# A change to a kernel

A Trainium2 kernel in raw Bass. Each change is traced through the code before it is run; then its result is given, and at the end why.

## The inputs

From the reference program:

~~~python
kernel_name = 'mk_early_fusion_d2_tok_img768_r4_2fb372'
~~~

The reference program's inputs, by name, type and shape:

~~~text
x: float32 [32, 96, 96, 3]
txt: float32 [32, 77, 192]
L0_tok_gamma: float32 [3840]
L0_tok_beta: float32 [3840]
L0_tok_W: float32 [3840, 192]
L0_tok_b: float32 [192]
L0_attn_w_qkv: float32 [576, 192]
L0_attn_w_proj: float32 [192, 192]
L0_attn_b_proj: float32 [192]
L0_ffn_v_w: float32 [192]
L0_ffn_v_b: float32 []
L0_ffn_gate_w: float32 [192, 8]
L0_ffn_gate_b: float32 [8]
L0_ffn_w1: float32 [8, 192, 768]
L0_ffn_b1: float32 [8, 768]
L0_ffn_w2: float32 [8, 768, 192]
L0_ffn_b2: float32 [8, 192]
L0_ffn_out_w: float32 [2, 192]
L0_ffn_out_b: float32 [192]
L0_ffn_bk_scale: float32 [192]
L1_attn_w_qkv: float32 [576, 192]
L1_attn_w_proj: float32 [192, 192]
L1_attn_b_proj: float32 [192]
L1_ffn_Wr: float32 [192, 8]
L1_ffn_W1: float32 [8, 192, 768]
L1_ffn_b1: float32 [8, 768]
L1_ffn_W2: float32 [8, 768, 192]
L1_ffn_b2: float32 [8, 192]
~~~

## The kernel

This version passes the check below. Parts that the changes do not touch are left out, as marked.

~~~python
from contextlib import ExitStack
import concourse.bass as bass
from concourse import mybir
F32 = mybir.dt.float32
F32R = mybir.dt.float32r
BF16 = mybir.dt.bfloat16
I32 = mybir.dt.int32
U32 = mybir.dt.uint32
ALU = mybir.AluOpType
ACT = mybir.ActivationFunctionType
AX = mybir.AxisListType
P = 128
S = 32
PATCH, CH, SHIFTS = 16, 3, 5
NPATCH = 36
NTXT = 77
T = NPATCH + NTXT
N = S * T
D = 192
HD = D // 2
HEADS, DH = 12, 16
G, R = 3, 4
E, F = 8, 768
FC = F // P
NF = PATCH * PATCH * SHIFTS * CH
NPIX = PATCH * PATCH * CH + 4 * PATCH * CH
KP = 120
NK = NPIX // KP
NTOK = S * NPATCH // P
TILES = 2 * N // P + E
ROW = 208
EPS_TOK, EPS = 1e-3, 1e-5
V_MAX, FEAT_MAX = 3.0, 10.0
UNUSED = 8192
C_EYE, C_TRI, C_ONE, C_IOTA, C_REV = 0, 128, 256, 384, 512
C_P1 = 640
C_IOT = C_P1 + 1
C_IOB = C_IOT + TILES
C_KEY = C_IOB + S
C_CEIL = C_KEY + E
NCEIL = N // P + 1
C_RST = C_CEIL + NCEIL
C_ALT = C_RST + E * S
C_NHALF = C_ALT + T
C_SEL = C_NHALF + S
C_LOW = C_SEL + S
C_END = C_LOW + 2
FR = 9
FEAT_OPS = 18
CHAIN_PER_TILE = 2
CHAIN_TILES = (T - 1) // CHAIN_PER_TILE
FEAT_TILE = CHAIN_TILES + 2
class Idx:
    def __init__(self, m, c, U, B=None):
        self.m, self.c, self.U, self.B = m, c, U, B or U
    def __add__(self, o):
        return Idx(self.m, self.c + o, self.U, self.B)
    @property
    def val(self):
        return self.c if isinstance(self.m, int) and self.m == 0 else self.U * self.m + self.c
    @property
    def par(self):
        return self.c % self.B
    @property
    def turn(self):
        q = self.c // self.B
        return q if isinstance(self.m, int) and self.m == 0 else self.m * (self.U // self.B) + q
    def live(self, n):
        return not (isinstance(self.m, int) and self.m == 0) or 0 <= self.c < n
    def first(self, n):
        return isinstance(self.m, int) and self.m == 0 and self.c < n
def steps(eng, body, first, last, whole, U, B=None):
    lo = -(-whole[0] // U)
    hi = max(lo, (whole[1] + 1) // U)
    for k in range(first, lo * U):
        body(Idx(0, k, U, B))
    if hi > lo:
        with eng.Fori(lo, hi) as m:
            for u in range(U):
                body(Idx(m, u, U, B))
    for k in range(hi * U, last + 1):
        body(Idx(0, k, U, B))
def fusion_kernel(nc, ins, out):
    with ExitStack() as ctx:
        def sb(name, shape, dt=F32):
            return ctx.enter_context(nc.sbuf_tensor(name, shape, dt))
        def dram(name, shape, dt=F32):
            return nc.dram_tensor(name, shape, dt, kind="Internal").ap()
        sems = {}
        def sem(name):
            if name not in sems:
                sems[name] = ctx.enter_context(nc.semaphore(name))
            return sems[name]
        tok_d = dram("tok_d", (S * NPATCH, D))
        rows_d = [dram(f"rows_d{L}", (N, ROW)) for L in range(2)]
        acc_d = [dram("acc_d", (N, D)), out.rearrange("s t d -> (s t) d")]
        feat_d = dram("feat_d", (FR, N))
        ps = ctx.enter_context(nc.psum_tensor("ps", [P, 8, 512], F32))
        cst = sb("cst", [P, C_END])
# ... lines 100 to 102 left out
        UT = 3
        with ExitStack() as early:
            def tb(name, shape, dt=F32):
                return early.enter_context(nc.sbuf_tensor(name, shape, dt))
# ... lines 107 to 116 left out
            brow = tb("brow", [1, D])
            tokb = tb("tokb", [1, D])
            tbias = tb("tbias", [P, D])
        w1 = sb("w1", [HD + 1, 2, E * F])
        w2 = sb("w2", [P, E * FC, D])
        b2 = sb("b2", [P, E * D])
        wpr = sb("wpr", [HD, 2, D])
        bpr = sb("bpr", [T, D])
        wg = sb("wg", [HD + 1, 2, E + 1])
        lgt = sb("lgt", [T, S * (E + 1)])
        epst = sb("epst", [P, 2])
        def load(q, dst, src, s, n=16):
            q.dma_start(dst, src).then_inc(sem(s), n)
        UA = 4
        bst = [sb(f"bst{i}", [T, 6]) for i in range(2)]
        bs2 = [sb(f"bs2{i}", [T, 6]) for i in range(2)]
        mv1 = [sb(f"mv1{i}", [T, 4]) for i in range(2)]
        mv2 = [sb(f"mv2{i}", [T, 4]) for i in range(2)]
        xn = [sb(f"xn{i}", [T, D]) for i in range(2)]
        hb = [sb(f"hb{i}", [T, D]) for i in range(2)]
        h2 = [sb(f"h2{i}", [T, D]) for i in range(UA)]
        x2 = [sb(f"x2{i}", [T, ROW]) for i in range(UA)]
        x2T = [sb(f"x2T{i}", [HD + 1, 2, T]) for i in range(2)]
        psc = sb("psc", [T, D])
        wprb = sb("wprb", [P, G, D], BF16)
        wraw = sb("wraw", [P, G, D])
        feat = sb("feat", [S, 7, T])
        fea = sb("fea", [S, FR, T], F32R)
        avec = sb("avec", [2 * S, T * 2])
        xy = sb("xy", [2 * S, T * 2])
        cur = [sb(f"cur{i}", [2 * S, 2]) for i in range(2)]
        sqj = sb("sqj", [2 * S, 2])
        nrm = sb("nrm", [2 * S, 2])
        gidx = sb("gidx", [P, TILES], U32)
        sidx = sb("sidx", [P, TILES], U32)
        eti = sb("eti", [1, TILES], I32)
        def tb(name, shape, dt=F32):
            return phase.enter_context(nc.sbuf_tensor(name, shape, dt))
        def ab(name, shape, dt=F32):
            return mid.enter_context(nc.sbuf_tensor(name, shape, dt))
        with ExitStack() as phase:
            H = tb("H", [T, S * D])
            wqh = tb("wqh", [P, 2, 2 * G, P], F32R)
            wql = tb("wql", [P, 2, 2 * G, P], F32R)
            wvh = tb("wvh", [P, 2, D], F32R)
            wvl = tb("wvl", [P, 2, D], F32R)
            wqr = tb("wqr", [P, 2, 2 * G, P])
            wvr = tb("wvr", [P, 2, D])
            xTh = [tb(f"xTh{i}", [P, 2, 2, T], F32R) for i in range(2)]
            xTl = [tb(f"xTl{i}", [P, 2, 2, T], F32R) for i in range(2)]
            with ExitStack() as mid:
                qT = [ab(f"qT{i}", [P, G, 2, T]) for i in range(2)]
                kT = [ab(f"kT{i}", [P, G, 2, T]) for i in range(2)]
                vv = [ab(f"vv{i}", [T, HEADS, 2 * DH]) for i in range(2)]
                avT = ab("avT", [P, G * T])
                mx = ab("mx", [T, HEADS])
                pr = ab("pr", [T, R, G, T])
                pT = ab("pT", [T, R, G, T])
                rs = ab("rs", [T, HEADS])
                on = ab("on", [T, HEADS, DH])
                oT = ab("oT", [HD, 2, T])
            with ExitStack() as mid:
                fT = ab("fT", [FR, N], F32R)
                spw = ab("spw", [FR, D])
                bks = ab("bks", [FR, D])
                spg = ab("spg", [FR, D])
                sph = ab("sph", [FR, D], F32R)
                spl = ab("spl", [FR, D], F32R)
                sps = ab("sps", [FR, D], F32R)
                waq = ab("waq", [HD, 2, 2 * G * P], F32R)
                wav = ab("wav", [HD, 2, D], F32R)
                onesr = ab("onesr", [P, P], F32R)
                wap = ab("wap", [P, G, D])
            with ExitStack() as mid:
                qTb = [ab(f"qTb{i}", [P, G, 2, T], BF16) for i in range(2)]
                kTb = [ab(f"kTb{i}", [P, G, 2, T], BF16) for i in range(2)]
                vb = [ab(f"vb{i}", [T, HEADS, 2 * DH], BF16) for i in range(UA)]
                binq = [ab(f"binq{i}", [T, R, G, T], BF16) for i in range(2)]
                oTb = ab("oTb", [P, G, T], BF16)
                ypr = ab("ypr", [T, D])
        with ExitStack() as phase:
            w1h = tb("w1h", [HD + 1, 2, E * F], F32R)
            with ExitStack() as mid:
                key = ab("key", [T, S, E])
                lg2 = ab("lg2", [T, S, E])
                sel = [ab(f"sel{i}", [T, S, E]) for i in range(2)]
                top = [ab(f"top{i}", [T, S]) for i in range(2)]
                kmx = [ab(f"kmx{i}", [T, S]) for i in range(2)]
                wts = ab("wts", [T, 4, S])
                msk = ab("msk", [T, E, S], BF16)
                incl = ab("incl", [T, E, S])
# ... lines 208 to 213 left out
                CK = 8
# ... lines 215 to 225 left out
            with ExitStack() as mid:
                UM = 4
# ... lines 228 to 241 left out
        left |= dict.fromkeys("m_gi m_si m_yw m_xT m_hT m_hc m_hd m_y m_dn m_xl".split(), TILES)
        left |= dict.fromkeys("m_act m_xc m_up".split(), 2 * TILES) | {"m_sc": 16 * TILES}
        left |= {f"m_g{p}": 16 * len(range(p, TILES, UM)) for p in range(UM)}
        def seen(eng, name, L, count):
            eng.wait_ge(sem(name), count + left[name] if L else count)
        def at(tile, i, n, width=None):
            return tile[:, bass.ds(i.val * n, width or n)]
        nhalf = cst[:, C_NHALF:C_NHALF + 1]
        block = ctx.enter_context(nc.Block())
        TOK = dict(first=-2, last=NTOK - 1, whole=(UT, NTOK - 1 - 2), U=UT)
        def tok_sync(e):
            load(e, cst[:, :], ins["consts"], "consts")
            load(e, gam[:, :, :, :], ins["tok_gb"], "gam_in")
            load(e, tokb[:, :], ins["L0_tok_b"].unsqueeze(0), "gam_in")
            load(e, mult[:, :], ins["mult"], "mult_in")
            for i in range(UT):
                load(e, pix[i][:, :], ins["pixels"][i * P:(i + 1) * P, :], f"pix_in{i}")
            for s in range(SHIFTS):
                load(e, wsh[:, s, :, :], ins["tok_w"][s], f"wsh_in{s}")
            Hv = H[:, :].rearrange("t (s d) -> t s d", d=D)
            load(e, Hv[NPATCH:T], ins["txt"].rearrange("s t d -> t s d"), "h_in0")
            load(e, wqr[:, :, :, :], ins["wqk0"], "w_in0")
            load(e, wvr[:, :, :], ins["wv0"], "w_in0")
            load(e, wpr[:, :, :], ins["wpr0"], "w_in0")
            load(e, bpr[:, :], ins["bpr0"], "w_in0")
            load(e, wg[:, :, :], ins["wg0"], "w_in0")
            def step(k):
                i = k + 5
                if i.c >= UT and i.live(NTOK):
                    e.wait_ge(sem("tk_cen"), i.val - 2)
                    load(e, pix[i.par][:, :], ins["pixels"][bass.ds(i.val * P, P), :], f"pix_in{i.par}")
                i = k
                if i.live(NTOK):
                    e.wait_ge(sem("tk_out"), i.val + 1)
                    load(e, tok_d[bass.ds(i.val * P, P), :], tout[i.par][:, :], f"tok_st{i.par}")
# ... lines 277 to 282 left out
            def step(k):
                i = k + 2
                if i.live(NTOK):
                    mu = tmu[i.par]
                    e.wait_ge(sem("tk_var"), i.val + 1)
                    e.tensor_tensor(mu[:, 2:3], mu[:, 1:2], epst[:, 0:1], ALU.add).then_inc(sem("tk_rs"), 1)
                    e.wait_ge(sem("tk_rs"), 2 * i.val + 1)
                    e.tensor_tensor(mu[:, 3:4], mu[:, 2:3], nhalf, ALU.pow).then_inc(sem("tk_rs"), 1)
# ... lines 291 to 312 left out
            def centre(i):
                mu = tmu[i.par]
                e.wait_ge(sem(f"pix_in{i.par}"), 16 * (i.turn + 1))
                if not i.first(UT):
                    e.wait_ge(sem("tk_T"), i.val - 2)
                e.tensor_tensor_reduce(cen[i.par][:, :], pix[i.par][:, :], mult[:, :], 1.0 / NF, 0.0,
                                       ALU.mult, ALU.add, mu[:, 0:1]).then_inc(sem("tk_mu"), 1)
                e.wait_ge(sem("tk_mu"), i.val + 1)
                e.tensor_scalar(cen[i.par][:, :], pix[i.par][:, :], mu[:, 0:1], None,
                                ALU.subtract).then_inc(sem("tk_cen"), 1)
            def step(k):
                i = k + 2
                if i.live(NTOK):
                    if i.first(1):
                        e.wait_ge(sem("mult_in"), 16)
                    centre(i)
                i = k + 1
                if i.live(NTOK):
                    e.wait_ge(sem("tk_T"), i.val + 1)
                    if not i.first(2):
                        e.wait_ge(sem("tk_mm"), i.val - 1)
                    e.tensor_copy(zT[i.par][:, NK // 2:, :],
                                  ps[0:KP, 2 * i.par + 1, :].rearrange("p (k t) -> p k t", t=P)
                                  ).then_inc(sem("tk_zd"), 1)
                i = k + 2
                if i.live(NTOK):
                    e.wait_ge(sem("tk_sq"), i.val + 1)
                    e.tensor_tensor_reduce(sq[:, :], sq[:, :], mult[:, :], 1.0 / NF, 0.0,
                                           ALU.mult, ALU.add, tmu[i.par][:, 1:2]).then_inc(sem("tk_var"), 1)
                i = k
                if i.live(NTOK):
                    if i.first(1):
                        weights()
                        e.wait_ge(sem("tbias"), 1)
                    e.wait_ge(sem("tk_mm"), i.val + 1)
                    e.wait_ge(sem("tk_rs"), 2 * i.val + 2)
                    if not i.first(UT):
                        e.wait_ge(sem(f"tok_st{i.par}"), 16 * i.turn)
                    e.scalar_tensor_tensor(out=tout[i.par][:, :], in0=ps[:, 6, 0:D], scalar=tmu[i.par][:, 3:4],
                                           in1=tbias[:, :], op0=ALU.mult, op1=ALU.add).then_inc(sem("tk_out"), 1)
            steps(e, step, **TOK)
        def tok_scalar(e):
            def step(k):
                i = k + 2
                if i.live(NTOK):
                    e.wait_ge(sem("tk_cen"), i.val + 1)
                    if not i.first(1):
                        e.wait_ge(sem("tk_var"), i.val)
                    e.activation(sq[:, :], cen[i.par][:, :], ACT.Square).then_inc(sem("tk_sq"), 1)
                i = k + 1
                if i.live(NTOK):
                    e.wait_ge(sem("tk_T"), i.val + 1)
                    if not i.first(2):
                        e.wait_ge(sem("tk_mm"), i.val - 1)
                    e.copy(zT[i.par][:, 0:NK // 2, :],
                           ps[0:KP, 2 * i.par, :].rearrange("p (k t) -> p k t", t=P)).then_inc(sem("tk_za"), 1)
            steps(e, step, **TOK)
        def tok_tensor(e):
            e.wait_ge(sem("consts"), 16)
            def beta():
                e.wait_ge(sem("gam_in"), 32)
                for s in range(SHIFTS):
                    e.wait_ge(sem(f"wsh_in{s}"), 16)
                    for k in range(NK):
                        mm = e.matmul(ps[0:1, 7, 0:D], gam[:, 1, s, k:k + 1], wsh[:, s, k, :],
                                      start=(s == 0 and k == 0), stop=(s == SHIFTS - 1 and k == NK - 1))
                mm.then_inc(sem("beta_w"), 1)
                e.wait_ge(sem("brow"), 1)
                e.matmul(ps[:, 7, 0:D], cst[0:1, C_ONE:C_ONE + P], brow[:, :],
                         start=True, stop=True).then_inc(sem("beta_b"), 1)
            def step(k):
                i = k + 1
                if i.live(NTOK):
                    e.wait_ge(sem("tk_cen"), i.val + 1)
                    if not i.first(2):
                        e.wait_ge(sem("tk_za"), i.val - 1)
                        e.wait_ge(sem("tk_zd"), i.val - 1)
                    for c in range(NK):
                        mm = e.transpose(ps[0:KP, 2 * i.par + c // 4, (c % 4) * P:(c % 4 + 1) * P],
                                         cen[i.par][:, c * KP:(c + 1) * KP], eye)
                    mm.then_inc(sem("tk_T"), 1)
                i = k
                if i.live(NTOK):
                    if i.first(1):
                        beta()
                        e.wait_ge(sem("weff"), SHIFTS * NK)
                    else:
                        e.wait_ge(sem("tk_out"), i.val)
                    e.wait_ge(sem("tk_za"), i.val + 1)
                    e.wait_ge(sem("tk_zd"), i.val + 1)
                    for c in range(NK):
                        mm = e.matmul(ps[:, 6, 0:D], zT[i.par][:, c, :], weff[:, c, :],
                                      start=(c == 0), stop=(c == NK - 1))
                    mm.then_inc(sem("tk_mm"), 1)
            steps(e, step, **TOK)
        AHEAD = (dict(stat=6, x=5, part=3, v=2), dict(stat=7, x=6, part=4, v=4))
        ATT = [dict(first=-AHEAD[L]["stat"], last=S, whole=(4, S - 1 - AHEAD[L]["stat"]), U=UA) for L in range(2)]
        HALVES = (slice(0, R // 2), slice(R // 2, R))
        def att_sync(e, L):
            Hv = H[:, :].rearrange("t (s d) -> t s d", d=D)
            if L == 0:
                for p in range(UT):
                    e.wait_ge(sem(f"tok_st{p}"), 16 * (NTOK // UT))
                load(e, Hv[0:NPATCH], tok_d.rearrange("(s t) d -> t s d", t=NPATCH), "h_in0")
                e.wait_ge(sem("tk_mm"), NTOK)
            else:
                e.wait_ge(sem("feats"), FEAT_OPS)
                load(e, feat_d.rearrange("c (s t) -> s c t", t=T), fea[:, :, :].bitcast(F32), "feat_st")
                seen(e, "m_dn", 0, TILES)
                load(e, wqr[:, :, :, :], ins["wqk1"], "w_in1")
                load(e, wvr[:, :, :], ins["wv1"], "w_in1")
                load(e, wraw[:, :, :], ins["wpr1"], "w_in1")
                load(e, bpr[:, :], ins["bpr1"], "w_in1")
                load(e, wg[:, :, :], ins["wg1"], "w_in1")
                e.wait_ge(sem("m_sc"), 16 * TILES)
                load(e, spw[:, :], ins["spec_w"], "sp_in")
                load(e, bks[:, :], ins["spec_s"], "sp_in")
                e.wait_ge(sem("feat_st"), 16)
                load(e, fT[:, :].bitcast(F32), feat_d, "feat_in")
            load(e, w1[:, :, :], ins[f"w1_{L}"], f"we_in{L}")
            load(e, w2[:, :, :], ins[f"w2_{L}"], f"we_in{L}")
            load(e, b2[:, :], ins[f"b2_{L}"], f"we_in{L}")
            def step(k):
                i = k
                if i.live(S):
                    seen(e, "a_h2", L, i.val + 1)
                    load(e, acc_d[L][bass.ds(i.val * T, T), :], h2[i.par][:, :], f"st_h{i.par}")
                i = k + -1
                if i.live(S):
                    seen(e, "a_x2", L, i.val + 1)
                    load(e, rows_d[L][bass.ds(i.val * T, T), :], x2[i.par][:, :], f"st_x{i.par}")
            steps(e, step, **ATT[L])
        def att_pool(e, L):
            st, xa, pa, va = (AHEAD[L][n_] for n_ in ("stat", "x", "part", "v"))
            if L == 0:
                for p in range(UA):
                    e.memset(x2[p][:, D:ROW], 0.0).then_inc(sem("x2_set"), 1)
                for p in range(2):
                    e.memset(vv[p][:, :, :], 1.0).then_inc(sem("v_set"), 1)
                e.wait_ge(sem("x2_set"), UA)
                for p in range(UA):
                    e.memset(x2[p][:, D:D + 1], 1.0).then_inc(sem("x2_set"), 1)
            else:
# ... lines 456 to 459 left out
            def rstd(m, mv, i):
                seen(e, m, L, i.val + 1)
                e.tensor_tensor(mv[0:T, 2:3], mv[0:T, 1:2], epst[0:T, 1:2], ALU.add).then_inc(sem(m + "r"), 1)
                seen(e, m + "r", L, 2 * i.val + 1)
                e.tensor_tensor(mv[0:T, 3:4], mv[0:T, 2:3], nhalf[0:T], ALU.pow).then_inc(sem(m + "r"), 1)
            def step(k):
                i = k + st
                if i.live(S):
                    rstd("a_mv", mv1[i.par % 2], i)
                i = k + 1
                if i.live(S):
                    seen(e, "a_ln", L, i.val + 1)
                    if not i.first(2):
                        seen(e, "a_h2", L, i.val - 1)
                    e.tensor_tensor(hb[i.par % 2][:, :], at(H, i, D), bpr[:, :], ALU.add).then_inc(sem("a_hb"), 1)
                i = k
                if i.live(S):
                    rstd("a_nv", mv2[i.par % 2], i)
            steps(e, step, **ATT[L])
        def part_view(b):
            return (ps[:, 4, 0:4 * T] if b == 4 else ps[:, 5, 0:2 * T]).rearrange("p (g i t) -> p g i t", i=2, t=T)
        def qk_tile(L, j):
            if L == 0:
                return (qT, kT)[j.c % 2][j.c // 2 % 2]
            return (qTb, kTb)[j.c % 2][j.c // 2 % 2]
        def att_vector(e, L):
# ... lines 486 to 498 left out
            def low(k):
                i = k + xa
                if i.live(S):
                    seen(e, "a_xc", L, i.val + 1)
                    pb = i.c // 2 % 2
                    e.tensor_tensor(xTl[pb][0:HD, :, i.c % 2, :], ps[0:HD, 4, 0:2 * T].rearrange("p (c t) -> p c t", c=2),
                                    xTh[pb][0:HD, :, i.c % 2, :], ALU.subtract).then_inc(sem("a_xl"), 1)
# ... lines 506 to 521 left out
            def step(k):
# ... lines 523 to 533 left out
                i = k + 1
                if i.live(S) and L == 0:
                    for h, rr in enumerate(HALVES):
                        sc = ps[0:T, rr, 0:G * T].rearrange("n r (g m) -> n r g m", g=G)
# ... lines 538 to 577 left out
                j = k + pa
                if j.live(S) and L == 1:
                    seen(e, "a_qm", L, j.val + 1)
                    if not j.first(UA):
                        seen(e, "a_s", L, 2 * (j.val - 2))
                    for b, gs in ((4, slice(0, 2)), (5, slice(2, 3))):
                        e.tensor_scalar(qk_tile(L, j)[:, gs, :, :], part_view(b), 0.0, 0.5,
                                        ALU.is_ge, ALU.subtract).then_inc(sem("a_qc"), 1)
                if L == 1 and k.live(S):
                    e.bn_aggr(mv2[k.par % 2][:, 0:2], bs2[k.par % 2][:, :]).then_inc(sem("a_nv"), 1)
                i = k
                if i.live(S) and L == 0:
                    av = ps[0:T, 6, 0:G * P].rearrange("n (h d) -> n h d", h=HEADS)
                    seen(e, "a_aT", L, i.val + 1)
# ... lines 592 to 597 left out
                i = k + 1
                if i.live(S) and L == 0:
                    seen(e, "a_pt", L, 2 * i.val + 2)
                    e.tensor_copy(pT[:, 2:4, :, :], ps[0:T, 2:4, 0:G * T].rearrange("m r (g n) -> m r g n", g=G)
# ... lines 602 to 607 left out
                if i.live(S):
                    seen(e, "a_g", L, i.val + 1)
                    e.tensor_copy(at(lgt, i, E + 1), ps[0:T, 7, 0:E + 1]).then_inc(sem("a_gc"), 1)
                if L == 0 and k.live(S):
                    e.bn_aggr(mv2[k.par % 2][:, 0:2], bs2[k.par % 2][:, :]).then_inc(sem("a_nv"), 1)
            steps(e, step, **ATT[L])
        def att_scalar(e, L):
# ... lines 615 to 621 left out
            def high(k):
                i = k + xa
                if i.live(S):
                    seen(e, "a_xT", L, i.val + 1)
                    if not i.first(UA):
                        seen(e, "a_v", L, i.val - 2)
                    e.copy(xTh[i.c // 2 % 2][0:HD, :, i.c % 2, :], ps[0:HD, 4, 0:2 * T].rearrange("p (c t) -> p c t", c=2)
                           ).then_inc(sem("a_xc"), 1)
            def step(k):
                def exp(h):
                    i = k + 1
                    if i.live(S) and L == 0:
                        seen(e, "a_sub", L, 2 * i.val + h + 1)
                        e.activation(pr[:, HALVES[h], :, :], pr[:, HALVES[h], :, :], ACT.Exp).then_inc(sem("a_e"), 1)
                exp(0)
                i = k
                if i.live(S):
                    seen(e, "a_av", L, i.val + 1)
                    if L == 0:
                        if not i.first(1):
                            seen(e, "a_aT", L, i.val)
                        e.copy(avT[:, :], ps[:, 6, 0:G * T]).then_inc(sem("a_ac"), 1)
                    else:
                        if not i.first(1):
                            seen(e, "a_pj", L, i.val)
                        e.copy(oTb[:, :, :], ps[:, 6, 0:G * T].rearrange("p (g t) -> p g t", g=G)
                               ).then_inc(sem("a_oc"), 1)
                exp(1)
                if L == 1:
                    high(k)
                i = k + 1
                if i.live(S) and L == 0:
                    seen(e, "a_pt", L, 2 * i.val + 1)
                    e.copy(pT[:, 0:2, :, :], ps[0:T, 0:2, 0:G * T].rearrange("m r (g n) -> m r g n", g=G)
                           ).then_inc(sem("a_pa"), 1)
                j = k + pa
                if j.live(S) and L == 0:
                    seen(e, "a_qm", L, j.val + 1)
                    if not j.first(UA):
                        seen(e, "a_s", L, 2 * (j.val - 2))
                    scale = 1.0 if j.c % 2 else DH ** -0.5
                    for b, gs in ((4, slice(0, 2)), (5, slice(2, 3))):
                        e.mul(qk_tile(L, j)[:, gs, :, :], part_view(b), scale).then_inc(sem("a_qc"), 1)
                i = k
                if i.live(S) and L == 0:
                    seen(e, "a_oT", L, i.val + 1)
                    if not i.first(1):
                        seen(e, "a_pj", L, i.val)
                    e.copy(oT[:, :, :], ps[0:HD, 6, 0:2 * T].rearrange("p (c t) -> p c t", c=2)).then_inc(sem("a_oc"), 1)
                i = k + -1
                if i.live(S):
                    seen(e, "a_x2T", L, i.val + 1)
                    if not i.first(2):
                        seen(e, "a_g", L, i.val - 1)
                    src = ps[:, 7, 0:2 * T].rearrange("p (c t) -> p c t", c=2)
                    e.copy(x2T[i.par % 2][0:HD, 0, :], src[0:HD, 0, :]).then_inc(sem("a_x2c"), 1)
                    e.copy(x2T[i.par % 2][:, 1, :], src[0:HD + 1, 1, :]).then_inc(sem("a_x2c"), 1)
                if L == 0:
                    high(k)
            steps(e, step, **ATT[L])
        def att_tensor(e, L):
# ... lines 683 to 693 left out
            def turn(k, h):
                i = k + 1
                if i.live(S) and L == 0:
                    seen(e, "a_e", L, 2 * i.val + h + 1)
                    for r in range(HALVES[h].start, HALVES[h].stop):
                        for g in range(G):
                            mm = e.transpose(ps[0:T, r, g * T:(g + 1) * T], pr[:, r, g, :], eye[0:T, 0:T])
                    mm.then_inc(sem("a_pt"), 1)
            def turn_x(k):
                i = k + xa
                if i.live(S):
                    seen(e, "a_ln", L, i.val + 1)
                    last = k + (pa - L)
                    if last.live(S):
                        seen(e, "a_qc", L, 2 * last.val + 2)
                    elif not i.first(1):
                        seen(e, "a_xl", L, i.val)
                    e.transpose(ps[0:HD, 4, 0:T], xn[i.par % 2][:, 0:HD], eye[0:T, 0:T])
                    e.transpose(ps[0:HD, 4, T:2 * T], xn[i.par % 2][:, HD:D], eye[0:T, 0:T]).then_inc(sem("a_xT"), 1)
            def turn_x2(k):
                i = k + -1
                if i.live(S):
                    seen(e, "a_x2", L, i.val + 1)
                    if (k + va).live(S):
                        seen(e, "a_vc", L, (k + va).val + 1)
                    elif (k + -2).live(S):
                        seen(e, "a_gc", L, k.val - 1)
                    e.transpose(ps[0:HD, 7, 0:T], x2[i.par][:, 0:HD], eye[0:T, 0:T])
                    e.transpose(ps[0:HD + 1, 7, T:2 * T], x2[i.par][:, HD:D + 1],
                                eye[0:T, 0:T]).then_inc(sem("a_x2T"), 1)
# ... lines 724 to 760 left out
            def project(k):
                i = k
                if i.live(S):
                    seen(e, "a_oc", L, i.val + 1)
                    if L == 0:
                        for c in range(2):
                            mm = e.matmul(ps[0:T, 6, 0:D], oT[:, c, :], wpr[:, c, :], start=(c == 0), stop=(c == 1))
                    else:
                        for g in range(G):
                            mm = e.matmul(ps[0:T, 6, 0:D], oTb[:, g, :], wprb[:, g, :],
                                          start=(g == 0), stop=(g == G - 1))
                    mm.then_inc(sem("a_pj"), 1)
            def step(k):
# ... lines 774 to 797 left out
                if i.live(S):
                    seen(e, "a_xl", L, i.val + 1)
                    if (k + -2).live(S):
                        seen(e, "a_gc", L, k.val - 1)
                    elif not i.first(1):
                        seen(e, "a_vc", L, i.val)
                    n_ = 2 * len(passes)
# ... lines 805 to 813 left out
                i = k
                if i.live(S) and L == 0:
                    seen(e, "a_ac", L, i.val + 1)
                    for g in range(G):
# ... lines 818 to 824 left out
                i = k
                if i.live(S) and L == 0:
                    seen(e, "a_on", L, i.val + 1)
                    o = on[:, :, :].rearrange("n h d -> n (h d)")
# ... lines 829 to 846 left out
        def prepare_scalar(e):
            e.wait_ge(sem("m_sc"), 16 * TILES)
            load(e, H[:, :].rearrange("t (s d) -> t s d", d=D), acc_d[0].rearrange("(s t) d -> t s d", t=T), "h_in1")
            e.wait_ge(sem("w_in1"), 80)
            e.copy(onesr[:, :], cst[:, C_ONE:C_ONE + P]).then_inc(sem("wabs"), 1)
            e.activation(waq[:, :, :], wqr[0:HD, :, :, :].rearrange("p c j o -> p c (j o)"), ACT.Abs).then_inc(sem("wabs"), 1)
            e.activation(wav[:, :, :], wvr[0:HD, :, :], ACT.Abs).then_inc(sem("wabs"), 1)
            e.activation(wap[:, :, :], wraw[:, :, :], ACT.Abs).then_inc(sem("wabs"), 1)
        def prepare_tensor(e):
# ... lines 856 to 868 left out
            e.wait_ge(sem("spg"), 5)
            for i in range(S):
                if i % 2 == 0 and i >= 8:
                    e.wait_ge(sem("sp_add"), i // 2 - 3)
                mm = e.matmul(ps[0:T, 4 + i // 2 % 4, (i % 2) * D:(i % 2 + 1) * D], fT[:, i * T:(i + 1) * T],
                              sps[:, :], start=True, stop=True)
                if i % 2:
                    mm.then_inc(sem("sp_mm"), 1)
        def features(e, part):
            seq = [(0, 6, 11)[part]]
            def chained(ins_):
                seq[0] += 1
                ins_.then_inc(sem("feats"), 1)
                e.wait_ge(sem("feats"), seq[0])
            fw = xy[0:S, :].rearrange("s (t c) -> s t c", c=2)
            av = avec[0:S, :].rearrange("s (t c) -> s t c", c=2)
            bw = ps[0:S, 6, 0:2 * T].rearrange("s (t c) -> s t c", c=2)
            alt = cst[0:S, C_ALT:C_ALT + T]
            e.wait_ge(sem("chain_b"), 1)
            f = [feat[:, j, :] for j in range(7)]
            if part == 0:
                chained(e.tensor_tensor(f[0], fw[:, :, 0], bw[:, ::-1, 0], ALU.add))
                chained(e.tensor_tensor(f[0], f[0], av[:, :, 0], ALU.subtract))
                chained(e.tensor_tensor(f[0], f[0], alt, ALU.mult))
                chained(e.tensor_tensor(f[1], fw[:, :, 1], bw[:, ::-1, 1], ALU.add))
                chained(e.tensor_tensor(f[1], f[1], av[:, :, 1], ALU.subtract))
                chained(e.tensor_tensor(f[2], f[0], f[0], ALU.mult))
            elif part == 1:
                chained(e.tensor_tensor(f[3], f[1], f[1], ALU.mult))
                chained(e.tensor_tensor(f[2], f[2], f[3], ALU.add))
                chained(e.reciprocal(f[4], f[2]))
                chained(e.tensor_tensor(f[5], f[0], f[4], ALU.mult))
                chained(e.scalar_tensor_tensor(out=f[6], in0=f[1], scalar=-1.0, in1=f[4], op0=ALU.mult, op1=ALU.mult))
            else:
                chained(e.tensor_scalar(feat[:, 5:7, :], feat[:, 5:7, :], FEAT_MAX, -FEAT_MAX, ALU.min, ALU.max))
                chained(e.tensor_copy(fea[:, 0:2, :], feat[:, 5:7, :]))
                chained(e.tensor_tensor(fea[:, 3:5, :], feat[:, 5:7, :], fea[:, 0:2, :], ALU.subtract))
                chained(e.tensor_copy(fea[:, 6:8, :], fea[:, 0:2, :]))
                for j, one in ((2, 1.0), (5, 0.0), (8, 1.0)):
                    e.memset(fea[:, j, :].bitcast(F32), one).then_inc(sem("feats"), 1)
        def prepare_vector(e):
            e.wait_ge(sem("sp_in"), 32)
            for n_, ins_ in enumerate((
                    lambda: e.tensor_tensor(spg[:, :], spw[:, :], bks[:, :], ALU.mult),
                    lambda: e.tensor_copy(sph[:, :], spg[:, :]),
                    lambda: e.tensor_tensor(spl[:, :], spg[:, :], sph[:, :], ALU.subtract),
                    lambda: e.tensor_scalar(spl[:, :], spl[:, :], cst[0:FR, C_LOW:C_LOW + 1], None, ALU.mult),
                    lambda: e.scalar_tensor_tensor(out=sps[:, :], in0=sph[:, :], scalar=cst[0:FR, C_LOW + 1:C_LOW + 2],
                                                   in1=spl[:, :], op0=ALU.mult, op1=ALU.add))):
                ins_().then_inc(sem("spg"), 1)
                e.wait_ge(sem("spg"), n_ + 1)
            e.wait_ge(sem("wabs"), 4)
            e.tensor_scalar(wqr[:, :, :, :], wqr[:, :, :, :], 0.0, 0.5, ALU.is_ge, ALU.subtract).then_inc(sem("signs0"), 1)
            e.tensor_scalar(wvr[:, :, :], wvr[:, :, :], 0.0, 0.5, ALU.is_ge, ALU.subtract).then_inc(sem("signs0"), 1)
            e.wait_ge(sem("signs0"), 2)
            e.wait_ge(sem("abs_sum"), 1)
            for c in range(2):
                two = lambda w: w[:, c, :, :].rearrange("p (b j) o -> p b (j o)", b=2)
                e.scalar_tensor_tensor(out=two(wqh), in0=ps[:, 0:2, 0:G * P], scalar=0.0, in1=two(wqr),
                                       op0=ALU.is_gt, op1=ALU.mult).then_inc(sem("signs"), 1)
                e.scalar_tensor_tensor(out=wvh[:, c, :], in0=ps[:, 2, 0:D], scalar=0.0, in1=wvr[:, c, :],
                                       op0=ALU.is_gt, op1=ALU.mult).then_inc(sem("signs"), 1)
            e.tensor_scalar(wprb[:, :, :], wraw[:, :, :], 0.0, 0.5, ALU.is_ge, ALU.subtract).then_inc(sem("signs"), 1)
            e.tensor_scalar(psc[:, :], ps[0:T, 3, 0:D], 4.0 / D, None, ALU.mult).then_inc(sem("psc"), 1)
            e.wait_ge(sem("h_in1"), 16)
            for j in range(S // 2):
                hj = H[:, 2 * j * D:2 * (j + 1) * D]
                e.wait_ge(sem("sp_mm"), j + 1)
                e.tensor_tensor(hj, hj, ps[0:T, 4 + j % 4, 0:2 * D], ALU.add).then_inc(sem("sp_add"), 1)
            e.wait_ge(sem("sp_add"), S // 2)
            e.wait_ge(sem("psc"), 1)
            e.wait_ge(sem("vb_set"), UA)
        KB = 2 * S
        def route_vector(e, L):
            seq = [0]
            def chained(ins_):
                seq[0] += 1
                ins_.then_inc(sem(f"r_dve{L}"), 1)
                e.wait_ge(sem(f"r_dve{L}"), seq[0])
            def bc(x, axis, shape):
                return x.unsqueeze(axis).broadcast_to(shape)
            TSE, TES = [T, S, E], [T, E, S]
# ... lines 951 to 1045 left out
        def route_scalar(e, L):
            seen(e, "r_gap", L, 1)
            e.activation(wts[:, 1, :], wts[:, 0, :], ACT.Exp).then_inc(sem("r_exp"), 1)
        def route_sync(e, L):
            for p in range(UA):
                seen(e, f"st_x{p}", L, 16 * (S // UA))
            e.wait_ge(sem(f"r_dve{L}"), ROUTE_COMB[L])
            load(e, rows_d[L].rearrange("(s t) c -> t s c", t=T)[:, :, D + 1:D + 1 + E], comb[:, :, :], f"comb{L}")
        EXP = dict(first=-2, last=TILES - 1, whole=(4, TILES - 1 - 4), U=UM)
        def exp_pool(e, L):
# ... lines 1056 to 1060 left out
            def copy_index(cur_, table, count, i):
                e.tensor_copy(cur_[i.par][:, :], at(table, i, 1)).then_inc(sem(count), 1)
            def gather(i):
                e.indirect_dma_start(out=xg[i.par][:, :], out_offset=None, in_=rows_d[L],
                                     in_offset=bass.IndirectOffsetOnAxis(ap=gcur[i.par][:, :], axis=0),
                                     bounds_check=bound, oob_is_err=False).then_inc(sem(f"m_g{i.par}"), 16)
# ... lines 1067 to 1074 left out
            def step(k):
                seen(e, "m_yw", L, k.val + 1)
                i = k + UM
                if i.live(TILES):
                    seen(e, "m_gi", L, i.val + 1)
                    seen(e, "m_xT", L, k.val + 1)
                    if (i + 1).live(TILES):
                        seen(e, f"m_g{(k + 1).par}", L, 16 * ((k + 1).turn + 1))
                        copy_index(gcur, gidx, "m_gi", i + 1)
                    gather(i)
                i = k
                seen(e, "m_si", L, i.val + 1)
                if not i.first(1):
                    seen(e, "m_sc", L, 16 * i.val)
                if (k + 1).live(TILES):
                    copy_index(scur, sidx, "m_si", k + 1)
                e.indirect_dma_start(out=acc_d[L], out_offset=bass.IndirectOffsetOnAxis(ap=scur[i.par][:, :], axis=0),
                                     in_=yw[i.par][:, :], in_offset=None, bounds_check=bound, oob_is_err=False,
                                     compute_op=ALU.add).then_inc(sem("m_sc"), 16)
            steps(e, step, first=0, last=TILES - 1, whole=(4, TILES - 1 - 5), U=UM)
            seen(e, "m_sc", L, 16 * TILES)
        def expert_of(e, i):
            return e.value_load(eti[0:1, bass.ds(i.val, 1)], min_val=0, max_val=E - 1)
        def exp_tensor(e, L):
# ... lines 1099 to 1103 left out
            def step(k):
                if k.live(TILES):
                    at_k = (id(k.m), k.c)
                    ex_dn = known.pop(at_k) if at_k in known else expert_of(e, k)
                if (k + 1).live(TILES):
                    ex_up = known[(id(k.m), k.c + 1)] = expert_of(e, k + 1)
                if L == 0 and k.first(TILES) and k.c == FEAT_TILE:
                    e.wait_ge(sem("chain"), 4 * (T - 1) + 3)
                    e.matmul(ps[0:S, 6, 0:2 * T], cst[0:2 * S, C_SEL:C_SEL + S], xy[:, :], start=True,
                             stop=True).then_inc(sem("chain_b"), 1)
                i = k
                if i.live(TILES):
                    seen(e, "m_act", L, 2 * i.val + 2)
                    for c in range(FC):
                        mm = e.transpose(ps[:, 2 + c // 3, (c % 3) * P:(c % 3 + 1) * P], hact[:, c * P:(c + 1) * P], eye)
                    mm.then_inc(sem("m_hT"), 1)
                i = k + 2
                if i.live(TILES):
                    seen(e, f"m_g{i.par}", L, 16 * (i.turn + 1))
                    if not i.first(1):
                        seen(e, "m_xl", L, i.val)
                    e.transpose(ps[0:HD, 5, 0:P], xg[i.par][:, 0:HD], eye)
                    e.transpose(ps[0:HD + 1, 5, P:2 * P], xg[i.par][:, HD:D + 1], eye).then_inc(sem("m_xT"), 1)
                i = k + 1
                if i.live(TILES):
                    seen(e, "m_xl", L, i.val + 1)
                    for b in range(2):
                        n_ = 0
                        for x_, w_ in ((xgTh, w1h), (xgTl, w1h), (xgTh, w1l)):
                            for c in range(2):
                                kk = HD + c
                                w = w_[0:kk, c, bass.ds(ex_up * F + b * (F // 2), F // 2)]
                                mm = e.matmul(ps[:, b, 0:F // 2], x_[i.par][0:kk, c, :], w, start=(n_ == 0), stop=(n_ == 5))
                                n_ += 1
                        mm.then_inc(sem("m_up"), 1)
                i = k
                if i.live(TILES):
                    seen(e, "m_hc", L, i.val + 1)
                    seen(e, "m_hd", L, i.val + 1)
                    if not i.first(1):
                        seen(e, "m_y", L, i.val)
                    w2f = w2[:, :, :].rearrange("p c d -> p (c d)")
                    for c in range(FC):
                        mm = e.matmul(ps[:, 4, 0:D], hTs[:, c, :], w2f[:, bass.ds(ex_dn * (FC * D) + c * D, D)],
                                      start=(c == 0), stop=(c == FC - 1))
                    mm.then_inc(sem("m_dn"), 1)
            steps(e, step, first=-2, last=TILES - 1, whole=(8, TILES - 1 - 2), U=2 * UM, B=UM)
        def split_scalar(e, L):
            e.wait_ge(sem(f"we_in{L}"), 48)
            seen(e, "a_gc", L, S)
            for x in range(E):
                e.copy(w1h[:, :, x * F:(x + 1) * F], w1[:, :, x * F:(x + 1) * F]).then_inc(sem("w1_hi"), 1)
        def split_pool(e, L):
            for x in range(E):
                e.wait_ge(sem("w1_hi"), E * L + x + 1)
                w = w1[:, :, x * F:(x + 1) * F]
                e.tensor_tensor(w.bitcast(F32R), w, w1h[:, :, x * F:(x + 1) * F], ALU.subtract).then_inc(sem("w1_lo"), 1)
        def exp_scalar(e, L):
            func = ACT.Gelu_apprx_tanh if L == 0 else ACT.Relu
            def step(k):
                i = k
                if i.live(TILES):
                    seen(e, "m_hT", L, i.val + 1)
                    if not i.first(1):
                        seen(e, "m_dn", L, i.val)
                    e.copy(hTs[:, 0:3, :], ps[:, 2, 0:3 * P].rearrange("p (c t) -> p c t", c=3)).then_inc(sem("m_hc"), 1)
                i = k + 2
                if i.live(TILES):
                    seen(e, "m_xT", L, i.val + 1)
                    if not i.first(UM):
                        seen(e, "m_up", L, 2 * (i.val - 3))
                    src = ps[:, 5, 0:2 * P].rearrange("p (c t) -> p c t", c=2)
                    e.copy(xgTh[i.par][0:HD, 0, :], src[0:HD, 0, :]).then_inc(sem("m_xc"), 1)
                    e.copy(xgTh[i.par][:, 1, :], src[0:HD + 1, 1, :]).then_inc(sem("m_xc"), 1)
                i = k + 1
                if i.live(TILES):
                    for b in range(2):
                        seen(e, "m_up", L, 2 * i.val + b + 1)
                        if b == 0 and not i.first(1):
                            seen(e, "m_hT", L, i.val)
                        e.activation(hact[:, b * (F // 2):(b + 1) * (F // 2)], ps[:, b, 0:F // 2], func
                                     ).then_inc(sem("m_act"), 1)
            steps(e, step, **EXP)
        def exp_vector(e, L):
# ... lines 1188 to 1198 left out
            def chain(k, u):
                t = 2 * k.val + u + 1
                done = 4 * (2 * k.val + u) + 3
                a, b = cur[u], cur[1 - u]
                e.wait_ge(sem("chain"), done)
                e.tensor_tensor_reduce(sqj[:, :], a[:, :], a[:, :], 1.0, 0.0, ALU.mult, ALU.add,
                                       nrm[:, 0:1]).then_inc(sem("chain"), 1)
                e.wait_ge(sem("chain"), done + 1)
                e.reciprocal(nrm[:, 1:2], nrm[:, 0:1]).then_inc(sem("chain"), 1)
                e.wait_ge(sem("chain"), done + 2)
                e.scalar_tensor_tensor(out=b[:, :], in0=a[:, :], scalar=nrm[:, 1:2], in1=avec[:, bass.ds(2 * t, 2)],
                                       op0=ALU.mult, op1=ALU.add).then_inc(sem("chain"), 1)
                e.wait_ge(sem("chain"), done + 3)
                e.tensor_copy(xy[:, bass.ds(2 * t, 2)], b[:, :]).then_inc(sem("chain"), 1)
            def low(i):
                if i.live(TILES):
                    seen(e, "m_xc", L, 2 * i.val + 2)
                    src = ps[:, 5, 0:2 * P].rearrange("p (c t) -> p c t", c=2)
                    e.tensor_tensor(xgTl[i.par][0:HD, 0, :], src[0:HD, 0, :], xgTh[i.par][0:HD, 0, :], ALU.subtract)
                    e.tensor_tensor(xgTl[i.par][:, 1, :], src[0:HD + 1, 1, :], xgTh[i.par][:, 1, :],
                                    ALU.subtract).then_inc(sem("m_xl"), 1)
            low(Idx(0, 0, UM))
            low(Idx(0, 1, UM))
            def step(k, with_chain):
                low(k + 2)
                i = k
                seen(e, "m_hT", L, i.val + 1)
                if not i.first(1):
                    seen(e, "m_dn", L, i.val)
                e.tensor_copy(hTs[:, 3:, :], ps[:, 3, 0:3 * P].rearrange("p (c t) -> p c t", c=3)).then_inc(sem("m_hd"), 1)
                if with_chain:
                    chain(k, 0)
                    chain(k, 1)
                ex = expert_of(e, i)
                seen(e, "m_dn", L, i.val + 1)
                e.tensor_tensor(yb[:, :], ps[:, 4, 0:D], b2[:, bass.ds(ex * D, D)], ALU.add).then_inc(sem("m_y"), 1)
                seen(e, "m_y", L, i.val + 1)
                if not i.first(UM):
                    seen(e, "m_sc", L, 16 * (i.val - 3))
                e.tensor_scalar(yw[i.par][:, :], yb[:, :], xg[i.par][:, bass.ds(ex + (D + 1), 1)], None,
                                ALU.mult).then_inc(sem("m_yw"), 1)
            if L == 0:
                assert CHAIN_TILES % UM == 0 and CHAIN_PER_TILE * CHAIN_TILES == T - 1
                steps(e, lambda k: step(k, True), first=0, last=CHAIN_TILES - 1, whole=(UM, CHAIN_TILES - 1), U=UM)
                for k in range(CHAIN_TILES, TILES):
                    step(Idx(0, k, UM), False)
                    if 0 <= k - FEAT_TILE < 3:
                        features(e, k - FEAT_TILE)
            else:
                steps(e, lambda k: step(k, False), first=0, last=TILES - 1, whole=(4, TILES - 1 - 4), U=UM)
        ROUTE_COMB, ROUTE_ALL = {}, {}
        @block.vector
        def _(e):
            tok_vector(e)
            for L in range(2):
                att_vector(e, L)
                ROUTE_ALL[L] = route_vector(e, L)
                ROUTE_COMB[L] = ROUTE_ALL[L] - 6
                exp_vector(e, L)
        @block.scalar
        def _(e):
            tok_scalar(e)
            for L in range(2):
                att_scalar(e, L)
                split_scalar(e, L)
                route_scalar(e, L)
                exp_scalar(e, L)
        @block.tensor
        def _(e):
            tok_tensor(e)
            for L in range(2):
                att_tensor(e, L)
                route_tensor(e, L)
                exp_tensor(e, L)
        @block.gpsimd
        def _(e):
            tok_pool(e)
            for L in range(2):
                att_pool(e, L)
                split_pool(e, L)
                exp_pool(e, L)
        @block.sync
        def _(e):
            tok_sync(e)
            for L in range(2):
                att_sync(e, L)
                route_sync(e, L)
def _constants():
# ... lines 1287 to 1299 left out
    c[:, C_RST:C_RST + E * S] = np.tile(np.arange(S) > 0, E)
    c[:, C_ALT:C_ALT + T] = 1 - 2 * (np.arange(T) % 2)
    c[:, C_NHALF:C_NHALF + S] = -0.5
    c[S:2 * S, C_SEL:C_SEL + S] = np.eye(S)
    c[FR - 3:FR, C_LOW] = 1
    c[0:FR - 3, C_LOW + 1] = 1
    return c
def _rim(a, fill=0):
    import numpy as np
    q = PATCH
    lead = a.shape[:-3]
    parts = (a[..., 1:q + 1, 1:q + 1, :], a[..., 0, 1:q + 1, :], a[..., q + 1, 1:q + 1, :],
             a[..., 1:q + 1, 0, :], a[..., 1:q + 1, q + 1, :])
    return np.concatenate([x.reshape(*lead, -1) for x in parts], axis=-1)
def _layout(a):
# ... lines 1315 to 1324 left out
    def spread(v):
        v = v.reshape(q, q, SHIFTS, CH, -1)
        r = np.zeros((SHIFTS, v.shape[-1], q + 2, q + 2, CH), v.dtype)
        for s, (di, dj) in enumerate(off):
            r[s, :, 1 + di:1 + di + q, 1 + dj:1 + dj + q] = v[:, :, s].transpose(3, 0, 1, 2)
        return _rim(r).transpose(0, 2, 1)
# ... lines 1331 to 1336 left out
    out["mult"] = np.tile((m > 0).sum(0).astype(np.float32)[None], (P, 1))
# ... lines 1338 to 1340 left out
    for L in range(2):
# ... lines 1342 to 1355 left out
        out[f"bpr{L}"] = np.tile(a[f"L{L}_attn_b_proj"][None], (T, 1))
# ... lines 1357 to 1374 left out
        out[f"b2_{L}"] = np.tile(c2.reshape(1, E * D), (P, 1))
    out["spec_w"] = np.tile(np.concatenate([a["L0_ffn_out_w"], a["L0_ffn_out_b"][None]], 0), (FR // 3, 1))
    out["spec_s"] = np.tile(a["L0_ffn_bk_scale"][None], (FR, 1))
    return {k: np.ascontiguousarray(v) for k, v in out.items()}
def kernel(**inputs):
# ... lines 1380 to 1385 left out
    for name, v in laid.items():
        arrays[f"in_{name}"] = v
        aps[name] = nc.dram_tensor(f"in_{name}", v.shape, mybir.dt.from_np(v.dtype), kind="ExternalInput").ap()
    out = nc.dram_tensor("out", (S, T, D), F32, kind="ExternalOutput").ap()
# ... lines 1390 to 1393 left out
~~~

## The check

Each version is built for the chip and then run in the instruction-level simulator with its race detector on. The run must end, and the outputs must be finite and agree with the reference within bounds. A version can fail by a data race, a semaphore race, a deadlock, NaN or inf, wrong values, a read of memory that it has not written, or a refusal by the build. The simulator fills memory that was never written with NaN and refuses most reads of bytes that still belong to an earlier tile.

## Change 1, to the kernel above

~~~diff
--- before.py
+++ after.py
@@ -140,6 +140,8 @@
         psc = sb("psc", [T, D])
         wprb = sb("wprb", [P, G, D], BF16)
         wraw = sb("wraw", [P, G, D])
+        spw = sb("spw", [FR, D])
+        bks = sb("bks", [FR, D])
         feat = sb("feat", [S, 7, T])
         fea = sb("fea", [S, FR, T], F32R)
         avec = sb("avec", [2 * S, T * 2])
@@ -177,8 +179,6 @@
                 oT = ab("oT", [HD, 2, T])
             with ExitStack() as mid:
                 fT = ab("fT", [FR, N], F32R)
-                spw = ab("spw", [FR, D])
-                bks = ab("bks", [FR, D])
                 spg = ab("spg", [FR, D])
                 sph = ab("sph", [FR, D], F32R)
                 spl = ab("spl", [FR, D], F32R)
@@ -416,6 +416,8 @@
                 load(e, Hv[0:NPATCH], tok_d.rearrange("(s t) d -> t s d", t=NPATCH), "h_in0")
                 e.wait_ge(sem("tk_mm"), NTOK)
             else:
+                load(e, spw[:, :], ins["spec_w"], "sp_in")
+                load(e, bks[:, :], ins["spec_s"], "sp_in")
                 e.wait_ge(sem("feats"), FEAT_OPS)
                 load(e, feat_d.rearrange("c (s t) -> s c t", t=T), fea[:, :, :].bitcast(F32), "feat_st")
                 seen(e, "m_dn", 0, TILES)
@@ -425,8 +427,6 @@
                 load(e, bpr[:, :], ins["bpr1"], "w_in1")
                 load(e, wg[:, :, :], ins["wg1"], "w_in1")
                 e.wait_ge(sem("m_sc"), 16 * TILES)
-                load(e, spw[:, :], ins["spec_w"], "sp_in")
-                load(e, bks[:, :], ins["spec_s"], "sp_in")
                 e.wait_ge(sem("feat_st"), 16)
                 load(e, fT[:, :].bitcast(F32), feat_d, "feat_in")
             load(e, w1[:, :, :], ins[f"w1_{L}"], f"we_in{L}")
@@ -908,6 +908,7 @@
                     e.memset(fea[:, j, :].bitcast(F32), one).then_inc(sem("feats"), 1)
         def prepare_vector(e):
             e.wait_ge(sem("sp_in"), 32)
+            e.wait_ge(sem("m_sc"), 16 * TILES)
             for n_, ins_ in enumerate((
                     lambda: e.tensor_tensor(spg[:, :], spw[:, :], bks[:, :], ALU.mult),
                     lambda: e.tensor_copy(sph[:, :], spg[:, :]),
@@ -1229,6 +1230,8 @@
                 if with_chain:
                     chain(k, 0)
                     chain(k, 1)
+                elif L == 0 and 0 <= k.c - FEAT_TILE < 3:
+                    features(e, k.c - FEAT_TILE)
                 ex = expert_of(e, i)
                 seen(e, "m_dn", L, i.val + 1)
                 e.tensor_tensor(yb[:, :], ps[:, 4, 0:D], b2[:, bass.ds(ex * D, D)], ALU.add).then_inc(sem("m_y"), 1)
@@ -1242,8 +1245,6 @@
                 steps(e, lambda k: step(k, True), first=0, last=CHAIN_TILES - 1, whole=(UM, CHAIN_TILES - 1), U=UM)
                 for k in range(CHAIN_TILES, TILES):
                     step(Idx(0, k, UM), False)
-                    if 0 <= k - FEAT_TILE < 3:
-                        features(e, k - FEAT_TILE)
             else:
                 steps(e, lambda k: step(k, False), first=0, last=TILES - 1, whole=(4, TILES - 1 - 4), U=UM)
         ROUTE_COMB, ROUTE_ALL = {}, {}
~~~

### Trace

1. Hunks.
 - Hunk 1 adds `spw`, `bks` as persistent [9, 192] F32 tensors, 768 B per partition each, after `wraw`.
 - Hunk 2 removes both from the second `mid` of phase 1, so `spg`, `sph`, `spl`, `sps`, `waq`, `wav`, `onesr`, `wap` slide down.
 - Hunk 3 issues the two `sp_in` loads at the head of `att_sync(1)`, ahead of `feats`, `m_dn` and `m_sc`.
 - Hunk 4 removes them from behind `m_sc`.
 - Hunk 5 adds a wait `m_sc` >= 16*TILES to `prepare_vector`.
 - Hunks 6 and 7 move `features` (PSUM bank 6, `feat`, `fea`, `feats`, `chain_b`) into `step`, between the `m_hd` copy and `expert_of`.

2. Space: is the peak higher?
 - Persistent, printed: 4836 (`cst`) + 49152 + 36864 + 6144 (`w1`, `w2`, `b2`) + about 29.4 KB of the rest = about 126.4 KB, plus 1536 now.
 - Phase base: `H` 24576, q weights 18432, v weights 4608, `xTh/xTl` 7232 = 54848.
 - Second `mid` before: 14464 + 6*768 + 6144 + 1536 + 512 + 2304 = 29568. Now 28032.
 - First `mid`: 10848 + 3072 + 1356 + 48 + 10848 + 48 + 768 + 904 = 27892, at most 28032 with each tile rounded to 32 B.
 - Old peak is base + 29568; new is base + 1536 + 28032, the same figure, about 210.9 KB against about 212,800. Hidden persistent tiles count equally on both sides.
 - Phase 2 holds 49152 plus partly hidden tiles. About 35 KB remains for them, and the printed uses suggest some 22 KB for the expert part; the hidden route tiles cannot be added up.

3. Does the persistent `spw` alias token-phase tiles? `early` is closed before `w1` is placed, so aliasing is possible in principle. `wpr` and `bpr`, lower in the stack, are loaded in `tok_sync` while the token phase runs. In any case `route_sync(0)` waits `r_dve0` before `att_sync(1)`; Vector reaches that count only after attention 0, hence after all token work. The early load meets no older user.

4. Who reads `spw`, `bks`? `spg = spw*bks` in `prepare_vector`, behind `e.wait_ge(sem("sp_in"), 32)`. Two loads at 16 each make 32 only when both have landed, so the shared semaphore is unambiguous. The hidden part of `prepare_tensor` is not judged; its printed part reads `sps`.

5. The old `sp_in` also carried `m_sc` = 1024 to Vector before it wrote `spg` over expert-phase bytes. Is that order kept? The new wait asks 16*64 = 1024, the layer 0 total. It covers every scatter's read of `yw` and the Pool index copies before them. Vector itself waited `m_dn` 64, which follows `m_hc` 64 from Scalar and all transposes of `xg`. The old `feats` order was Vector's own. Nothing is lost.

6. New overlaps from the slide, relative to the `mid` base: `spg` at 14464..15232, `sph` 15232..16000. The third `mid` has `oTb` from 14016 and `ypr` after it, to about 15.5 KB. Could Scalar write `oTb` while Vector still reads `spg`? Vector waits `spg` after each of the five operations, then runs preparation and layer 1 attention. `oTb` needs `a_av` of layer 1, which comes from that Vector work. Ordered. `waq`, `wav`, `wap` are written by Scalar after `m_sc` and `w_in1`; their extents stay clear of `fT`.

7. Loops for `features`. T=113, CHAIN_TILES=56, FEAT_TILE=58, TILES=64. Vector tiles 56..63 are static, so `k.c` is the tile: parts 0, 1, 2 at 58, 59, 60. Tiles 0..55 have `with_chain` true and never reach the `elif`; layer 1 is barred by `L == 0`. Counts 6+5+7 = 18 = FEAT_OPS.

8. Deadlock at tile 58? Tensor loops m=1..6, then 56..63 statically, so `k.first(TILES)` holds at 58. It waits `chain` 451 = 3+4*112, reached by Vector at tile 55, and issues `chain_b` before its tile 58 transposes. Vector at 58 passes `low(60)` and `m_hT` 59, both later on Tensor than `chain_b`, increments `m_hd` 59, then enters `features`. Tensor's `m_dn` 59 needs only `m_hc`, `m_hd` 59 and `m_y` 58, all given already. No cycle. Tile 59 and 60 parts wait only on `feats` of Vector itself.

9. Data of `features`: `xy`'s last copy is carried by `chain` 451 through `chain_b`. Bank 6 is used by no other printed expert instruction (banks 0 to 5), and the next Tensor write there in printed code follows `spg` 5, after the Vector reads. `yb` and `yw` keep their `m_y` and `m_sc` waits; `expert_of` is read after `features` and used at once.

10. Weighing: the riskiest new access is Vector's write of `spg` over expert-phase bytes, closed by the added `e.wait_ge(sem("m_sc"), 16 * TILES)`. What remains is unseen route-phase space and hidden `prepare_tensor` lines. The forecast is a pass.

Verdict before the run: it passes the check (chance of passing: 90 in 100).

### Result

The version passed the check.

## Why change 1 passed

A near version failed with a data race:

~~~text
RaceCondition: Single-core race (core 0)
WRITE(spg) without proper synchronization with prior op READ(yw2) that updates m_sc to 1008, but this WRITE only waited on m_sc >= 960. The prior op is SDMA packets on SWDGE queue 0 (qPoolDynamic) engines 0,1,2,3,4,5,6,7,8,9,10,11,12,13,14,15 (#126 on engine 0).
Prior Instruction I-13894 :  PL DMACopy out=[dt.float32@acc_d_set:[[192, 3616], [1, 192]]] in=[dt.float32@yw2_set:[[192, 128], [1, 192]], dt.uint32@scur2_set:[[1, 128], [1, 1]], R[Pool_val_3615_13673]] queue=qPoolDynamic mode=Copy oob_is_err=False cce_op=AluOpType.add single_packet=False ant_dge_precooked=False  update:S[m_sc]+=16
[cut]
~~~

From that version to this one:

~~~diff
--- before.py
+++ after.py
@@ -909,4 +909,5 @@
         def prepare_vector(e):
             e.wait_ge(sem("sp_in"), 32)
+            e.wait_ge(sem("m_sc"), 16 * TILES)
             for n_, ins_ in enumerate((
                     lambda: e.tensor_tensor(spg[:, :], spw[:, :], bks[:, :], ALU.mult),
~~~

The weakest place is Vector's first write of `spg`, which reuses bytes of the expert phase. Before the change `sp_in` gave that order at second hand: `att_sync` waited `m_sc` at `16 * TILES` before it issued the two loads. Now the loads leave at the head of the layer 1 branch, so `sp_in` at 32 says nothing about the scatters. Vector's own last wait on `m_sc` is `16 * (i.val - 3)` at tile 63, which is 960.

The near version lacks only `e.wait_ge(sem("m_sc"), 16 * TILES)` in `prepare_vector`. Its message names WRITE(spg) against READ(yw2), an update to 1008 and a wait of only 960. The value 1008 is 16 * 63, the scatter of tile 62, and 62 modulo 4 gives `yw2`. With the line in place Vector waits for 1024, so every layer 0 scatter has finished reading its `yw`.

The rule comes from the message, and the Trainium skill's DMA page agrees: only the full completion count of a transfer shows that it is done. The moved `features` calls hold too. Tensor issues `chain_b` before its tile 58 transposes, and Vector has given `m_hd` 59 before `features` waits.

On a chip. No chip run of this version is shown, and a pass in the simulator leaves that open.

The trace in hindsight. The forecast was right. Step 5 decided it: it saw that the old `sp_in` had carried `m_sc` 1024 to Vector and that the new wait restores this for every read of `yw`. The near run confirms that hazard. One sentence of step 8 is too narrow: the parts at tiles 59 and 60 do not wait only on `feats`, since `features` opens every part with `e.wait_ge(sem("chain_b"), 1)`. That wait was already met at tile 58, so the finding of no deadlock stands. Recounted and correct are the 29568 and 28032 byte totals, 1024, `chain` 451 = 3 + 4*112, and the 6+5+7 = 18 `feats` increments. The result settles, for build and simulator, the doubts left open: the phase 2 space with its hidden route tiles (step 2), the hidden part of `prepare_tensor` (steps 4 and 9), and the overlap with `oTb` and `ypr` (step 6), whose writers are partly left out.

To carry over. When a load is issued earlier, list the waits that stood before it on its queue, and check that each consumer relying on its semaphore for the release of reused bytes now waits for that release itself, or still gets that order at second hand through another wait, up to the last scatter's full count.
